# Two-layer sparse graph convolution, session attention pooling and item scoring for recommendation

A Trainium2 kernel in raw Bass, and a series of changes to it. Each change is traced through the code, then its result is given.

Two rounds of a sparse product are run over chunks of 512 edges: ACT copies column indices into `cur`, Pool gathers rows into the eight slots of `ring`, SP turns `gathered` into `chunks_landed`, DVE builds weighted one-hot matrices, and PE multiplies them into four PSUM banks. DVE adds each bank to a 128-row block of `sumA` or `sumB` and squares the block for its row norms. Norms are scaled out on DVE and ACT, the two layers and `E` are averaged with additions on DVE and Pool, and the result is stored and, with its rows normalized, transposed into `graphT`. Session loops then gather sequence rows, apply tanh and sigmoid gates, pool them and score each session against all items. Ordering between engines, and between dependent DVE instructions, is by counted semaphores.

## The inputs

The reference program's inputs, by name, type and shape:

~~~text
r_items: int32 [1024, 50]
r_inputs: int32 [1024, 50]
r_alias_inputs: int32 [1024, 50]
L0_rec_adj_row: int32 [200000]
L0_rec_adj_col: int32 [200000]
L0_rec_adj_val: float32 [200000]
L0_rec_E: float32 [12500, 128]
L0_rec_pos_emb: float32 [50, 128]
L0_rec_w1: float32 [256, 128]
L0_rec_w2: float32 [128, 1]
L0_rec_glu1_w: float32 [128, 128]
L0_rec_glu1_b: float32 [128]
L0_rec_glu2_w: float32 [128, 128]
~~~

## The kernel

This version passes the check below. Parts that the changes do not touch are left out, as marked.

~~~python
from contextlib import ExitStack
import concourse.bass as bass
from concourse import mybir
ALU = mybir.AluOpType
ACT = mybir.ActivationFunctionType
AX_X = mybir.AxisListType.X
F32 = mybir.dt.float32
I32 = mybir.dt.int32
P = 128
LAYERS = 2
BLOCK = 128
TPC = 4
SLOTS = 8
BANKS = 4
UNROLL = 8
NOWHERE = 1 << 20
STAGES = 4
NC = 512
W_K = 12.0
EPS = 1e-12
def rec_kernel(nc, items, inputs, alias, adj_row, adj_col, adj_val, E, pos_emb, w1, w2, glu1_w, glu1_b, glu2_w, out):
    N, D = E.shape
    B, L = items.shape
    NNZ = adj_row.shape[0]
    FULL = NNZ // P
    REST = NNZ - FULL * P
    CHUNKS_E = -(-NNZ // (P * TPC))
    NB = -(-N // BLOCK)
    NP = NB * BLOCK
    STEPS = CHUNKS_E + NB - 1
    TC = -(-NNZ // (P * P))
    SC = -(-STEPS // P)
    LAPS = CHUNKS_E // SLOTS
    KB = B // P
    GS = [4] * (L // 4) + ([L % 4] if L % 4 else [])
    NG = len(GS)
    NCH = -(-N // NC)
    PAIRS = -(-NCH // 2)
    USES = [len(range(i, PAIRS, STAGES)) for i in range(STAGES)]
    C0 = 2
    SHARE = [0] * C0 + [NCH // (NG - C0) + (i < NCH % (NG - C0)) for i in range(NG - C0)]
    CHUNKS = [list(range(sum(SHARE[:g]), sum(SHARE[:g + 1]))) for g in range(NG)]
    LOOPS = STEPS // UNROLL
    FT = FULL % P
    assert 0 < REST < P and LOOPS * UNROLL == STEPS and D == P and TC * P >= CHUNKS_E * TPC
    assert FT and UNROLL % BANKS == 0 and UNROLL % 2 == 0 and L <= LOOPS and 2 * (LOOPS - NB // 2) >= 0
    h1_dram = nc.dram_tensor("h1_dram", (NP, D), F32, kind="Internal").ap()
    graph_dram = nc.dram_tensor("graph_dram", (NP, D), F32, kind="Internal").ap()
    with ExitStack() as ctx:
        def sb(name, shape, dt=F32):
            return ctx.enter_context(nc.sbuf_tensor(name, shape, dt))
        def sem(name):
            return ctx.enter_context(nc.semaphore(name))
        def pb(name, shape):
            return ctx.enter_context(nc.psum_tensor(name, shape, F32))
        sumA = sb("sumA", [P, NB, BLOCK])
        sumB = sb("sumB", [P, NB, BLOCK])
        seq = sb("seq", [P, 2, L, D])
        share3 = sb("share3", [P, 5 * SC * P])
        share1 = sb("share1", [P, max(STAGES * 2 * NC, (SLOTS + 2) * TPC * D)])
        ring = share1[:, 0:SLOTS * TPC * D]
        onehot = share1[:, SLOTS * TPC * D:(SLOTS + 2) * TPC * D].rearrange("p (s t f) -> p s t f", s=2, t=TPC)
        stage = share1[:, 0:STAGES * 2 * NC].rearrange("p (s f) -> p s f", s=STAGES)
        share2 = sb("share2", [P, max(3 * TC * P, 8 * NC)])
        rowT = share2[:, 0:TC * P]
        valT = share2[:, TC * P:2 * TC * P]
        colT = share2[:, 2 * TC * P:3 * TC * P].bitcast(I32)
        z = share2[:, 0:2 * NC].rearrange("p (s f) -> p s f", s=2)
        gate = share2[:, 2 * NC:4 * NC].rearrange("p (s f) -> p s f", s=2)
        x_sum = share2[:, 4 * NC:5 * NC]
        sess_sum = share2[:, 5 * NC:6 * NC].rearrange("p (j d) -> p j d", d=D)
        xT = share2[:, 6 * NC:8 * NC].rearrange("p (s f) -> p s f", s=2)
        slot_at = share3[0:1, 1 * SC * P:2 * SC * P].bitcast(I32)
        need_of = share3[0:1, 2 * SC * P:3 * SC * P].bitcast(I32)
        col_at = share3[0:1, 3 * SC * P:4 * SC * P].bitcast(I32)
        sum_at = share3[0:1, 4 * SC * P:5 * SC * P].bitcast(I32)
        free_at = sb("free_at", [1, SLOTS + CHUNKS_E], I32)
        first_row = share3[:, 0:SC * P]
        rel = sb("rel", [P, 2, TPC])
        cur = sb("cur", [P, SLOTS * TPC], I32)
        ident = sb("ident", [P, P])
        scol_i = sb("scol_i", [P, SC], I32)
        scol = sb("scol", [P, SC])
        ccol = sb("ccol", [P, SC])
        bcol = sb("bcol", [P, SC])
        ssq = sb("ssq", [P, NB])
        nrm = sb("nrm", [P, NB])
        inv = sb("inv", [P, NB])
        cur_seq = sb("cur_seq", [P, 2, L], I32)
        rcnt = sb("rcnt", [P, KB])
# ... lines 91 to 218 left out
        CH = 14
        CB = NB // CH
        assert CB * CH == NB and LOOPS <= L + CH
        HELPED = [c % 3 == 1 for c in range(CH)]
        def piece(rows, c):
            return rows[:, c * CB:(c + 1) * CB, :]
        def piece_flat(rows, c):
            return piece(rows, c).rearrange("p b f -> p (b f)")
        def nth(c):
            return HELPED[:c].count(HELPED[c])
        def chunks(eng, body):
            with eng.Fori(0, LAPS) as lap:
                for i in range(SLOTS):
                    body(lap * SLOTS + i, lap, i)
            for i in range(CHUNKS_E - LAPS * SLOTS):
                body(LAPS * SLOTS + i, LAPS, i)
        def sessions(body):
            def run(eng):
                body(0, 0, 0)
                body(1, 0, 1)
                with eng.Fori(1, KB // 2) as j:
                    body(j * 2, j, 0)
                    body(j * 2 + 1, j, 1)
            return run
        def laps(body):
            def run(eng):
                body(0, 0, 0, (True, False, False))
                body(1, 0, 1, (True, True, False))
                with eng.Fori(1, KB // 2) as j:
                    body(j * 2, j, 0, (True, True, True))
                    body(j * 2 + 1, j, 1, (True, True, True))
                body(KB, KB // 2, 0, (False, True, True))
                body(KB + 1, KB // 2, 1, (False, False, True))
            return run
        def wait(eng, s, count):
            if not (isinstance(count, int) and count <= 0):
                eng.wait_ge(s, count)
        def width(c):
            return min(NC, N - c * NC)
        def score_slot(kap, par, c):
            return (NCH * par + c) % 2, kap * NCH + (NCH * par + c) // 2
        TABLES, TABLES_F = [], []
# ... lines 261 to 267 left out
        def _(sp):
            sp.wait_ge(pads_made, 3)
            for f, arr in enumerate((adj_col, adj_row, adj_val)):
                a = arr if f < 2 else arr.bitcast(I32)
                full = (TC - 1) * P * P
                sp.dma_start(tiles_sb[:, f, 0:TC - 1, :], a[0:full].rearrange("(k p e) -> p k e", p=P, e=P)).then_inc(edges_landed[f], 16)
                sp.dma_start(tiles_sb[0:FT, f, TC - 1, :], a[full:FULL * P].rearrange("(p e) -> p e", e=P)).then_inc(edges_landed[f], 16)
                sp.dma_start(tiles_sb[FT:FT + 1, f, TC - 1, 0:REST], a[FULL * P:NNZ].rearrange("(a e) -> a e", a=1)).then_inc(edges_landed[f], 16)
            for i, arr in enumerate((items, inputs, alias)):
                sp.dma_start(ids_i[:, i, :, :], arr.rearrange("(k p) l -> p k l", p=P)).then_inc(ids_landed, 16)
            sp.dma_start(w1_sb[:], w1.rearrange("(a p) d -> p a d", p=P)).then_inc(weights_landed, 16)
            sp.dma_start(w2_row[:], w2.rearrange("d a -> a d").to_broadcast([P, D])).then_inc(weights_landed, 16)
            sp.dma_start(glu_sb[:, 0, :], glu1_w).then_inc(weights_landed, 16)
            sp.dma_start(glu_sb[:, 1, :], glu2_w).then_inc(weights_landed, 16)
            sp.dma_start(b1_row[:], glu1_b.rearrange("(a d) -> a d", a=1).to_broadcast([P, D])).then_inc(weights_landed, 16)
            sp.dma_start(pos_sb, pos_emb).then_inc(weights_landed, 16)
            def landed(rnd):
                def body(c, lap, slot):
                    sp.wait_ge(gathered[slot], (lap + 1) * (16 * TPC) + rnd * (16 * TPC * (LAPS + (slot < CHUNKS_E % SLOTS))))
                    sp.nop(nofuse=True).then_inc(chunks_landed, 1)
                chunks(sp, body)
            landed(0)
            for c in range(CH):
                sp.wait_ge(rows_ready[HELPED[c]], nth(c) + 1)
                sp.dma_start(h1_dram[c * CB * BLOCK:(c + 1) * CB * BLOCK, :].rearrange("(j p) d -> p j d", p=P),
                             sumA[:, c * CB:(c + 1) * CB, :]).then_inc(h_stored, 16)
            sp.wait_ge(e_pad, 1)
            whole = (NB - 1) * P
            sp.dma_start(e_rows[:, 0:whole].rearrange("p (j d) -> p j d", d=D), E[0:whole, :].rearrange("(j p) d -> p j d", p=P))\
                .then_inc(e_landed, 16)
            sp.dma_start(e_rows[0:N - whole, whole:whole + D], E[whole:N, :]).then_inc(e_landed, 16)
            landed(1)
            for c in range(CH):
                if HELPED[c]:
                    sp.wait_ge(rows_ready[2], nth(c) + 1)
                else:
                    sp.wait_ge(rows_ready[0], HELPED.count(False) + nth(c) + 1)
                sp.dma_start(graph_dram[c * CB * BLOCK:(c + 1) * CB * BLOCK, :].rearrange("(j p) d -> p j d", p=P),
                             sumA[:, c * CB:(c + 1) * CB, :]).then_inc(g_stored, 16)
            def store(k, kap, par):
                for u in range(PAIRS):
                    cs = [c for c in (2 * u, 2 * u + 1) if c < NCH]
                    for c in cs:
                        bank, before = score_slot(kap, par, c)
                        sp.wait_ge(scores_out[bank], before + 2)
                        sp.nop(nofuse=True)
                    n0, n1 = cs[0] * NC, min(N, (cs[-1] + 1) * NC)
                    sp.dma_start(out[bass.ds(k * P, P), n0:n1], stage[:, u % STAGES, 0:n1 - n0]).then_inc(stored[u % STAGES], 16)
            for i in range(STAGES):
                sp.nop(nofuse=True).then_inc(stored[i], 16)
            sessions(store)(sp)
            for i in range(STAGES):
                sp.wait_ge(stored[i], 16 * USES[i] * KB + 16)
        @block.gpsimd
        def _(pool):
            pool.memset(tiles_sb[:, 0, TC - 1, :], 0).then_inc(pads_made, 1)
            pool.memset(tiles_sb[:, 1, TC - 1, :], NOWHERE).then_inc(pads_made, 1)
            pool.memset(tiles_sb[:, 2, TC - 1, :], 0).then_inc(pads_made, 1)
            pool.memset(ident[:], 0.0).then_inc(ident_zero, 1)
            pool.wait_ge(ident_zero, 1)
            pool.affine_select(out=ident[:], in_=ident[:], compare_op=ALU.not_equal, fill=1.0, base=0,
                               pattern=[[-1, P]], channel_multiplier=1).then_inc(ident_made, 1)
            pool.memset(last_one, 0.0).then_inc(ident_zero, 1)
            pool.wait_ge(ident_zero, 2)
            pool.affine_select(out=last_one, in_=last_one, compare_op=ALU.not_equal, fill=1.0, base=-(P - 1),
                               pattern=[[0, P]], channel_multiplier=1).then_inc(last_made, 1)
            pool.iota(chunk_no, pattern=[[1, CHUNKS_E]], base=0, channel_multiplier=0).then_inc(iotas_made, 1)
            pool.iota(stage_no, pattern=[[1, SC * P]], base=0, channel_multiplier=0).then_inc(iotas_made, 1)
            pool.iota(scol_i[:], pattern=[[P, SC]], base=0, channel_multiplier=1).then_inc(iotas_made, 1)
            pool.iota(iota_i, pattern=[[1, BLOCK]], base=0, channel_multiplier=0).then_inc(iotas_made, 1)
            pool.memset(sumA[:], 0.0).then_inc(sumA_zero, 1)
            for rnd in range(LAYERS):
                src = E if rnd == 0 else h1_dram
                if rnd == 1:
                    pool.wait_ge(h_stored, 16 * CH)
                def body(c, lap, slot):
                    pool.wait_ge(idx_ready, c + (rnd * CHUNKS_E + 1))
                    pool.nop(nofuse=True)
                    for t in range(TPC):
                        at = slot * TPC + t
                        pool.indirect_dma_start(ring[:, at * D:(at + 1) * D], None, src[:, :],
                                                bass.IndirectOffsetOnAxis(ap=cur[:, at:at + 1], axis=0)).then_inc(gathered[slot], 16)
                chunks(pool, body)
            for c in range(CH):
                if HELPED[c]:
                    pool.wait_ge(scaled, nth(c) + 1)
                    pool.tensor_tensor(piece_flat(sumA, c), piece_flat(sumA, c), piece_flat(sumB, c), ALU.add).then_inc(rows_ready[2], 1)
            pool.wait_ge(g_stored, 16 * CH)
            pool.wait_ge(seq_idx_ready, 1)
            def gather(k, kap, par):
                wait(pool, x_ready, (k - 1) * NG)
                pool.tensor_copy(cur_seq[:, par, :], seq_idx[:, bass.ds(k * L, L)]).then_inc(cur_seq_made, 1)
                pool.wait_ge(cur_seq_made, k + 1)
                pool.nop(nofuse=True)
                for g in range(NG):
                    if not (isinstance(k, int) and k < 2):
                        pool.wait_ge(sess_added, (k - 2) * NG + g + 1)
                    pool.nop(nofuse=True)
                    for l in range(4 * g, 4 * g + GS[g]):
                        pool.indirect_dma_start(seq[:, par, l, :], None, graph_dram[:, :],
                                                bass.IndirectOffsetOnAxis(ap=cur_seq[:, par, l:l + 1], axis=0)).then_inc(seq_landed[par][g], 16)
            sessions(gather)(pool)
        @block.scalar
        def _(act):
            act.wait_ge(iotas_made, 4)
            act.activation(iota_ps, iota_i, ACT.Copy).then_inc(iota_ready, 1)
            for m, (dst, k, w) in enumerate(TABLES):
                if m % 2 == 1:
                    act.wait_ge(tile_T, m + 1)
                    act.activation(dst[:, k * P:k * P + w], ps_tab[:, 1, 0:w], ACT.Copy).then_inc(tile_out[1], 1)
            act.wait_ge(tile_out[0], 2)
            act.wait_ge(tile_out[1], 2)
            for rnd in range(LAYERS):
                if rnd == 0:
                    for c in range(SLOTS):
                        act.activation(cur[:, c * TPC:(c + 1) * TPC], colT[:, c * TPC:(c + 1) * TPC], ACT.Copy).then_inc(idx_ready, 1)
                    act.wait_ge(stage_tables, 1)
                def body(c, lap, slot):
                    free = act.value_load(free_at[0:1, bass.ds(c, 1)], min_val=0, max_val=STEPS)
                    act.wait_ge(steps_done, free + (rnd * STEPS + DONE0))
                    act.activation(cur[:, slot * TPC:(slot + 1) * TPC], colT[:, bass.ds(c * TPC, TPC)], ACT.Copy).then_inc(idx_ready, 1)
                if rnd == 0:
                    with act.Fori(1, LAPS) as lap:
                        for i in range(SLOTS):
                            body(lap * SLOTS + i, lap, i)
                    for i in range(CHUNKS_E - LAPS * SLOTS):
                        body(LAPS * SLOTS + i, LAPS, i)
                else:
                    chunks(act, body)
                act.wait_ge(squared, (rnd + 1) * STEPS + 1)
                act.activation(nrm[:], ssq[:], ACT.Sqrt).then_inc(nrm_made, 1)
                act.wait_ge(inv_made, rnd + 1)
                acc = (sumA, sumB)[rnd]
                for c in range(CH):
                    if HELPED[c]:
                        for j in range(c * CB, (c + 1) * CB):
                            t = act.activation(acc[:, j, :], acc[:, j, :], ACT.Copy, scale=inv[:, j:j + 1])
                        t.then_inc((rows_ready[1], scaled)[rnd], 1)
            for c in range(CH):
                if HELPED[c]:
                    act.wait_ge(rows_ready[2], nth(c) + 1)
                else:
                    act.wait_ge(rows_ready[0], HELPED.count(False) + nth(c) + 1)
                act.activation(piece_flat(sumB, c), piece_flat(sumA, c), ACT.Square).then_inc(graph_sq, 1)
            act.wait_ge(graph_ssq, CH)
            act.activation(nrm[:], ssq[:], ACT.Sqrt).then_inc(graph_nrm, 1)
            for q in range(1, NCH, 2):
                act.wait_ge(graph_T, q + 1)
                w = min(4, NB - 4 * q) * P
                act.activation(graphT[:, q * NC:q * NC + w], ps_big[:, q % 4, 0:w], ACT.Copy).then_inc(graph_out[1], 1)
            def evacuate(k, kap, par, c):
                bank, before = score_slot(kap, par, c)
                if bank == 1:
                    act.wait_ge(scored, k * NCH + c + 1)
                    u = c // 2
                    act.wait_ge(stored[u % STAGES], (k * USES[u % STAGES] + u // STAGES) * 16 + 16)
                    act.activation(stage[:, u % STAGES, c % 2 * NC:c % 2 * NC + width(c)], ps_s[:, 1, 0:width(c)], ACT.Copy)\
                        .then_inc(scores_out[1], 1)
            def turned(k, par, g):
                n = k * NG + g
                act.wait_ge(x_ready, n + 1)
                wait(act, w_ready, n - 1)
                wait(act, x_added, n - 1)
                w = GS[g] * P
                act.activation(xT[:, (par + g) % 2, 0:w], ps_x[:, (par + g) % 2, 0:w], ACT.Copy).then_inc(x_copied, 1)
            def bend(k, g):
                n = k * NG + g
                act.wait_ge(w_ready, n + 1)
                wait(act, g_ready, n - NG + 1)
                for j in range(GS[g]):
                    l = 4 * g + j
                    t = act.activation(nh[:, l * P:(l + 1) * P], ps_w[:, j * P:(j + 1) * P], ACT.Tanh,
                                       bias=posW[:, L - 1 - l:L - l])
                t.then_inc(tanh_done, 1)
            def squash(k, par, g):
                n = k * NG + g
                act.wait_ge(z_made, n + 1)
                wait(act, beta_made, n - 1)
                w = GS[g] * P
                act.activation(gate[:, (par + g) % 2, 0:w], z[:, (par + g) % 2, 0:w], ACT.Sigmoid).then_inc(gate_made, 1)
            def root(k):
                act.wait_ge(sess_ssq, k + 1)
                act.activation(sess_n[:, 1:2], sess_n[:, 0:1], ACT.Sqrt).then_inc(sess_nrm, 1)
# ... lines 451 to 470 left out
        def _(pe):
            pe.wait_ge(ident_made, 1)
            for m, (dst, k, w) in enumerate(TABLES):
                f = TABLES_F[m]
                pe.wait_ge(tile_f, f + 1)
                if m >= 2:
                    pe.wait_ge(tile_out[m % 2], m // 2)
                for i in range(w // P):
                    t = pe.transpose(ps_tab[:, m % 2, i * P:(i + 1) * P], tiles_sb[:, f, k + i, :].bitcast(F32), ident[:])
                t.then_inc(tile_T, 1)
            pe.wait_ge(last_made, 1)
            for i in range(2):
                pe.wait_ge(tile_out[i], len(TABLES[i::2]))
            pe.matmul(ps_big[:, 0, 0:CHUNKS_E], last_one, rowT[:, TPC - 1:CHUNKS_E * TPC:TPC], start=True, stop=True).then_inc(last_rows, 1)
            for k in range(SC):
                pe.wait_ge(spread_made, k + 1)
# ... lines 487 to 496 left out
            for rnd in range(LAYERS):
                with pe.Fori(0, LOOPS) as r:
                    for i in range(UNROLL):
# ... lines 500 to 502 left out
                        pe.wait_ge(onehot_made, s + (rnd * (STEPS + 1) + 1))
                        pe.wait_ge(chunks_landed, need + rnd * CHUNKS_E)
                        pe.wait_ge(added, s + (rnd * STEPS + 1))
                        for t in range(TPC):
                            mm = pe.matmul(ps_big[:, i % BANKS, 0:D], onehot[:, i % 2, t, :], ring[:, bass.ds(at + t * D, D)],
                                           start=(t == 0), stop=(t == TPC - 1))
                        mm.then_inc(steps_done, 1)
            pe.wait_ge(g_stored, 16 * CH)
            for q in range(NCH):
                if q >= 4:
                    pe.wait_ge(graph_out[q % 2], q // 2 - 1)
                for i in range(min(4, NB - 4 * q)):
                    j = 4 * q + i
                    if j % (CB) == 0:
                        pe.wait_ge(graph_unit, j // (CB) + 1)
                    t = pe.transpose(ps_big[:, q % 4, i * P:(i + 1) * P], sumB[:, j, :], ident[:])
                t.then_inc(graph_T, 1)
            pe.wait_ge(graph_out[0], -(-NCH // 2))
            pe.wait_ge(graph_out[1], NCH // 2)
            def turn(k, kap, par, g):
                n = k * NG + g
                pe.wait_ge(seq_landed[par][g], (kap + 1) * (GS[g] * 16))
                wait(pe, x_copied, n - 1)
                for j in range(GS[g]):
                    t = pe.transpose(ps_x[:, (par + g) % 2, j * P:(j + 1) * P], seq[:, par, 4 * g + j, :], ident[:])
                t.then_inc(x_ready, 1)
            def product(k, par, g):
                n = k * NG + g
                pe.wait_ge(x_copied, n + 1)
                wait(pe, tanh_done, n)
                w = GS[g] * P
                pe.matmul(ps_w[:, 0:w], w1_sb[:, 1, :], xT[:, (par + g) % 2, 0:w], start=True, stop=True).then_inc(w_ready, 1)
            def hidden(k):
                pe.wait_ge(hs_ready, k + 1)
                pe.matmul(hg_ps, hsT, gluT[:, 1, :], start=True, stop=True).then_inc(hg_ready, 1)
            def gates(k, par, g):
                n = k * NG + g
                pe.wait_ge(tanh_done, n + 1)
                wait(pe, z_made, n - 1)
                for j in range(GS[g]):
                    l = 4 * g + j
                    t = pe.matmul(ps_g[:, (par + g) % 2, j * P:(j + 1) * P], nh[:, l * P:(l + 1) * P], gluT[:, 0, :],
                                  start=True, stop=True)
                t.then_inc(g_ready, 1)
            def turn_sel(k, weighs):
                pe.wait_ge(sel_ready, k + 1)
                if weighs:
                    pe.wait_ge(hg_copied, k + 2)
                pe.transpose(selT_ps, sel, ident[:]).then_inc(selT_ready, 1)
            def score(k, kap, par, c):
                if c == 0:
                    pe.wait_ge(selT_copied, k + 1)
                bank, before = score_slot(kap, par, c)
                pe.wait_ge(scores_out[bank], before + 1)
                pe.matmul(ps_s[:, bank, 0:width(c)], selT, graphT[:, c * NC:c * NC + width(c)], start=True, stop=True)\
                    .then_inc(scored, 1)
# ... lines 559 to 578 left out
        def _(dve):
            links = [0]
            def link(ins):
                links[0] += 1
                ins.then_inc(prep, 1)
                dve.wait_ge(prep, links[0])
# ... lines 585 to 589 left out
            for m, (dst, k, w) in enumerate(TABLES):
                if m % 2 == 0:
                    dve.wait_ge(tile_T, m + 1)
                    dve.tensor_copy(dst[:, k * P:k * P + w], ps_tab[:, 0, 0:w]).then_inc(tile_out[0], 1)
            dve.wait_ge(last_rows, 1)
            link(dve.tensor_copy(key_i, ps_big[:, 0, 0:CHUNKS_E]))
# ... lines 596 to 600 left out
            link(dve.tensor_scalar(free_at[:, SLOTS:], key[0:1, :], 1.0, None, ALU.add))
            link(dve.tensor_copy(scol[:], scol_i[:]))
            for k in range(SC):
                link(dve.tensor_scalar(junk, key, scol[:, k:k + 1], 0.0, ALU.is_lt, ALU.add, accum_out=ccol[:, k:k + 1]))
            link(dve.tensor_tensor(bcol[:], scol[:], ccol[:], ALU.subtract))
            link(dve.memset(spread, 1.0))
            for k in range(SC):
                dve.tensor_scalar(spread[:, k, :], spread[:, k, :], bcol[:, k:k + 1], None, ALU.mult).then_inc(spread_made, 1)
            dve.wait_ge(blocks_ready, 1)
            row = ps_big[0:1, 1, 0:SC * P]
            link(dve.tensor_scalar(first_row, ps_big[:, 1, 0:SC * P], float(BLOCK), None, ALU.mult))
            link(dve.tensor_scalar(sum_at, row, float(BLOCK), None, ALU.mult))
            link(dve.tensor_tensor(chunk_i, stage_no[0:1, :], row, ALU.subtract))
            link(dve.tensor_scalar(need_of, chunk_i, 1.0, None, ALU.add))
            link(dve.tensor_scalar(col_at, chunk_i, float(TPC), None, ALU.mult))
            link(dve.tensor_scalar(chunk_i, chunk_i, SLOTS - 1, None, ALU.bitwise_and))
            link(dve.tensor_scalar(slot_at, chunk_i, float(TPC * D), None, ALU.mult))
            dve.memset(tick[:, 0:1], 0.0).then_inc(stage_tables, 1)
            dve.wait_ge(tile_out[1], len(TABLES[1::2]))
            dve.wait_ge(iota_ready, 1)
            dve.wait_ge(weights_T, 1)
            dve.tensor_copy(posT[:], ps_misc[:, 0:L])
            dve.tensor_copy(gluT[:].rearrange("p a d -> p (a d)"), ps_misc[:, 64:64 + 2 * P]).then_inc(weights_out, 1)
            dve.wait_ge(pos_product, 1)
            dve.tensor_copy(posW[:], ps_misc[:, 0:L])
            dve.wait_ge(sumA_zero, 1)
            dve.memset(tick[:, 0:1], 0.0).then_inc(added, ADD0)
            dve.wait_ge(ids_landed, 48)
            link(dve.tensor_scalar(items_f[:], ids_i[:, 0, :, :], float(N - 1), 0.0, ALU.min, ALU.max))
            link(dve.tensor_scalar(mask, ids_i[:, 1, :, :].rearrange("p k l -> p (k l)"), 0.0, None, ALU.not_equal))
            link(dve.tensor_reduce(rcnt[:], mask.rearrange("p (k l) -> p k l", l=L), AX_X, ALU.add))
            link(dve.reciprocal(rcnt[:], rcnt[:]))
            link(dve.tensor_copy(alias_f[:], ids_i[:, 2, :, :].rearrange("p k l -> p (k l)")))
            dve.tensor_copy(iota50, iota_i[:, 0:L]).then_inc(picked, 1)
            dve.memset(tick[:, 1:2], 0.0).then_inc(squared, 1)
            dve.memset(tick[:, 0:1], 0.0).then_inc(steps_done, DONE0)
            def pick_items(l):
                for k in range(KB):
                    dve.wait_ge(picked, l * KB + k + 1)
                    at = k * L + l
                    dve.scalar_tensor_tensor(out=pick, in0=iota50, scalar=alias_f[:, bass.ds(at, 1)], in1=items_f[:, k, :],
                                             op0=ALU.is_equal, op1=ALU.mult, accum_out=seq_idx_f[:, bass.ds(at, 1)]).then_inc(picked, 1)
            def clear(r):
                rows = sumB[:].rearrange("p b f -> p (b f)")[:, bass.ds((r - L) * (CB * BLOCK), CB * BLOCK)]
                dve.tensor_scalar(rows, rowT[:, 0:CB * BLOCK], 0.0, None, ALU.mult).then_inc(zeroed, 1)
            for rnd in range(LAYERS):
                acc = (sumA, sumB)[rnd]
                accf = acc[:].rearrange("p b f -> p (b f)")
                def square(s, b):
                    dve.wait_ge(added, s + (rnd * STEPS + ADD0 + 1))
                    dve.wait_ge(squared, s + (rnd * STEPS + 1))
                    rows = accf[:, bass.ds(b, BLOCK)]
                    dve.scalar_tensor_tensor(out=sq_junk, in0=rows, scalar=1.0, in1=rows, op0=ALU.mult, op1=ALU.mult,
                                             accum_out=ssq[:, bass.ds(b >> (BLOCK.bit_length() - 1), 1)]).then_inc(squared, 1)
                def make_onehot(s, i, between=None):
                    col = dve.value_load(col_at[0:1, bass.ds(s, 1)], min_val=0, max_val=CHUNKS_E * TPC)
                    dve.wait_ge(steps_done, s + (rnd * STEPS + 1 + DONE0 - 2))
                    dve.tensor_scalar(rel[:, i % 2, :], rowT[:, bass.ds(col, TPC)], first_row[:, bass.ds(s, 1)], None,
                                      ALU.subtract).then_inc(rel_made, 1)
                    if between:
                        between()
                    dve.wait_ge(rel_made, s + (rnd * (STEPS + 1) + 1))
                    for t in range(TPC):
                        ins = dve.tensor_scalar(onehot[:, i % 2, t, :], iota_ps, rel[:, i % 2, t:t + 1], valT[:, bass.ds(col + t, 1)],
                                                ALU.is_equal, ALU.mult)
                    ins.then_inc(onehot_made, 1)
                def body(r, extra):
                    b = None
                    for i in range(UNROLL):
                        s = r * UNROLL + i
                        before = (lambda s=s - 1, b=b: square(s, b)) if i else None
                        make_onehot(s + 1, i + 1, before)
                        b = dve.value_load(sum_at[0:1, bass.ds(s, 1)], min_val=0, max_val=(NB - 1) * BLOCK)
                        dve.wait_ge(steps_done, s + (rnd * STEPS + 1 + DONE0))
                        dve.wait_ge(added, s + (rnd * STEPS + ADD0))
                        dve.wait_ge(squared, s + (rnd * STEPS + 1))
                        dst = accf[:, bass.ds(b, BLOCK)]
                        dve.tensor_tensor(dst, dst, ps_big[:, i % BANKS, 0:D], ALU.add).then_inc(added, 1)
                    extra(r)
                    square(s, b)
                def nothing(r):
                    pass
                def add_e(r):
                    dve.wait_ge(e_landed, 32)
                    at = (r - (LOOPS - NB // 2)) * (2 * D)
                    dst = sumA[:].rearrange("p b f -> p (b f)")[:, bass.ds(at, 2 * D)]
                    dve.tensor_tensor(dst, dst, e_rows[:, bass.ds(at, 2 * D)], ALU.add).then_inc(added_e, 1)
                    dve.wait_ge(added_e, (r - (LOOPS - NB // 2)) * 2 + 1)
                    dve.tensor_scalar(dst, dst, 1.0 / (LAYERS + 1), None, ALU.mult).then_inc(added_e, 1)
                make_onehot(0, 0)
                if rnd == 0:
                    with dve.Fori(0, L) as r:
                        body(r, pick_items)
                    with dve.Fori(L, LOOPS) as r:
                        body(r, clear)
                    for c in range(LOOPS - L, CH):
                        clear(L + c)
                    dve.wait_ge(zeroed, CH)
                    dve.wait_ge(picked, KB * L + 1)
                    link(dve.tensor_scalar(seq_idx_f, seq_idx_f, float(1 - NP), None, ALU.add))
                    link(dve.tensor_tensor(seq_idx_f, seq_idx_f, mask, ALU.mult))
                    link(dve.tensor_scalar(seq_idx[:], seq_idx_f, float(NP - 1), None, ALU.add))
                    dve.memset(tick[:, 0:1], 0.0).then_inc(seq_idx_ready, 1)
                else:
                    with dve.Fori(0, LOOPS - NB // 2) as r:
                        body(r, nothing)
                    with dve.Fori(LOOPS - NB // 2, LOOPS) as r:
                        body(r, add_e)
                    dve.wait_ge(added_e, NB // 2 * 2)
                if rnd == 0:
                    dve.memset(e_rows[:, (NB - 1) * D:NB * D], 0.0).then_inc(e_pad, 1)
                dve.wait_ge(nrm_made, rnd + 1)
                dve.tensor_scalar(nrm[:], nrm[:], EPS, (1.0, LAYERS + 1.0)[rnd], ALU.max, ALU.mult).then_inc(tail_v, 1)
                dve.wait_ge(tail_v, rnd + 1)
                dve.reciprocal(inv[:], nrm[:]).then_inc(inv_made, 1)
                dve.wait_ge(inv_made, rnd + 1)
                for c in range(CH):
                    if HELPED[c]:
                        continue
                    if rnd == 0:
                        ins = dve.tensor_tensor(piece(acc, c), piece(acc, c),
                                                inv[:, c * CB:(c + 1) * CB].unsqueeze(2).to_broadcast([P, CB, BLOCK]), ALU.mult)
                    else:
                        for j in range(c * CB, (c + 1) * CB):
                            dst = sumA[:, j, :]
                            ins = dve.scalar_tensor_tensor(out=dst, in0=acc[:, j, :], scalar=inv[:, j:j + 1], in1=dst,
                                                           op0=ALU.mult, op1=ALU.add)
                    ins.then_inc(rows_ready[0], 1)
            for c in range(CH):
                w = CB * BLOCK
                dve.wait_ge(graph_sq, c + 1)
                dve.tensor_reduce(ssq[:, c * CB:(c + 1) * CB],
                                  sumB[:, c * CB:(c + 1) * CB, :], AX_X, ALU.add).then_inc(graph_ssq, 1)
            dve.wait_ge(graph_nrm, 1)
            dve.tensor_scalar(nrm[:], nrm[:], EPS, None, ALU.max).then_inc(tail_v, 1)
            dve.wait_ge(tail_v, LAYERS + 1)
            dve.reciprocal(inv[:], nrm[:]).then_inc(tail_v, 1)
            dve.wait_ge(tail_v, LAYERS + 2)
            for j in range(NB):
                ins = dve.tensor_scalar(sumB[:, j, :], sumA[:, j, :], inv[:, j:j + 1], None, ALU.mult)
                if (j + 1) % (CB) == 0:
                    ins.then_inc(graph_unit, 1)
            for q in range(0, NCH, 2):
                dve.wait_ge(graph_T, q + 1)
                w = min(4, NB - 4 * q) * P
                dve.tensor_copy(graphT[:, q * NC:q * NC + w], ps_big[:, q % 4, 0:w]).then_inc(graph_out[0], 1)
            def add_x(k, par, g):
                n = k * NG + g
                dve.wait_ge(x_copied, n + 1)
                w = GS[g] * P
                x = xT[:, (par + g) % 2, 0:w]
                if g == 0:
                    wait(dve, hs_ready, k)
                    dve.tensor_copy(x_sum, x).then_inc(x_added, 1)
                else:
                    dve.wait_ge(x_added, n)
                    dve.tensor_tensor(x_sum[:, 0:w], x_sum[:, 0:w], x, ALU.add).then_inc(x_added, 1)
            def mean(k):
                dve.wait_ge(x_added, (k + 1) * NG)
                dve.tensor_reduce(hsT, x_sum.rearrange("p (j b) -> p b j", b=P), AX_X, ALU.add).then_inc(hs_ready, 1)
            def share(k):
                dve.wait_ge(hg_ready, k + 1)
                wait(dve, z_made, k * NG)
                dve.scalar_tensor_tensor(out=hg, in0=hg_ps, scalar=rcnt[:, bass.ds(k, 1)], in1=b1_row[:],
                                         op0=ALU.mult, op1=ALU.add).then_inc(hg_copied, 1)
                dve.wait_ge(hg_copied, k + 1)
            def add_z(k, par, g):
                n = k * NG + g
                w = GS[g] * P
                dve.wait_ge(g_ready, n + 1)
                wait(dve, gate_made, n - 1)
                dve.tensor_tensor(z[:, (par + g) % 2, 0:w].rearrange("p (j b) -> p j b", b=P),
                                  ps_g[:, (par + g) % 2, 0:w].rearrange("p (j b) -> p j b", b=P),
                                  hg.unsqueeze(1).to_broadcast([P, GS[g], P]), ALU.add).then_inc(z_made, 1)
            def weigh(k, par, g):
                n = k * NG + g
# ... lines 777 to 797 left out
            def session(k):
                dve.wait_ge(sess_added, (k + 1) * NG)
                wait(dve, sel_ready, k)
                dve.tensor_reduce(sess, sess_sum.rearrange("p j d -> p d j"), AX_X, ALU.add).then_inc(sess_made, 1)
                dve.wait_ge(sess_made, k + 1)
                dve.scalar_tensor_tensor(out=sess_sq, in0=sess, scalar=1.0, in1=sess, op0=ALU.mult, op1=ALU.mult,
                                         accum_out=sess_n[:, 0:1]).then_inc(sess_ssq, 1)
            def select(k):
                dve.wait_ge(sess_nrm, k + 1)
                dve.tensor_scalar(sess_n[:, 2:3], sess_n[:, 1:2], EPS, None, ALU.max).then_inc(sel_chain, 1)
                dve.wait_ge(sel_chain, k * 2 + 1)
                dve.reciprocal(sess_n[:, 3:4], sess_n[:, 2:3]).then_inc(sel_chain, 1)
                dve.wait_ge(sel_chain, k * 2 + 2)
                dve.tensor_scalar(sel, sess, sess_n[:, 3:4], W_K, ALU.mult, ALU.mult).then_inc(sel_ready, 1)
            def selected(k):
                dve.wait_ge(selT_ready, k + 1)
                dve.tensor_copy(selT, selT_ps).then_inc(selT_copied, 1)
            def evacuate(k, kap, par, c):
                bank, before = score_slot(kap, par, c)
                if bank == 0:
                    dve.wait_ge(scored, k * NCH + c + 1)
                    u = c // 2
                    dve.wait_ge(stored[u % STAGES], (k * USES[u % STAGES] + u // STAGES) * 16 + 16)
                    dve.tensor_copy(stage[:, u % STAGES, c % 2 * NC:c % 2 * NC + width(c)], ps_s[:, 0, 0:width(c)])\
                        .then_inc(scores_out[0], 1)
# ... lines 823 to 845 left out
            dve.wait_ge(graph_out[1], NCH // 2)
            dve.memset(tick[:, 0:1], 0.0).then_inc(scores_out[0], 1)
            nc.disable_value_cache = True
            laps(lap)(dve)
_INS = ['r_items', 'r_inputs', 'r_alias_inputs', 'L0_rec_adj_row', 'L0_rec_adj_col', 'L0_rec_adj_val', 'L0_rec_E',
        'L0_rec_pos_emb', 'L0_rec_w1', 'L0_rec_w2', 'L0_rec_glu1_w', 'L0_rec_glu1_b', 'L0_rec_glu2_w']
_OUTS = [((1024, 12500), 'float32')]
def kernel(**inputs):
# ... lines 854 to 859 left out
    for name in _INS:
        a = _np.ascontiguousarray(inputs[name])
        arrays[f"in_{name}_dram"] = a
        args.append(nc.dram_tensor(f"in_{name}_dram", a.shape, _mybir.dt.from_np(a.dtype), kind="ExternalInput").ap())
    for i, (shape, dtype) in enumerate(_OUTS):
        dt = _mybir.dt.from_np(_np.dtype(dtype))
        args.append(nc.dram_tensor(f"out_{i}_dram", shape, dt, kind="ExternalOutput").ap())
# ... lines 867 to 870 left out
~~~

## The check

Each version is built for the chip and then run in the instruction-level simulator with its race detector on. The run must end, and the outputs must be finite and agree with the reference within bounds. A version can fail by a data race (a PSUM bank conflict among them), a semaphore race, a deadlock, NaN or inf, wrong values, a read of memory that it has not written, or a refusal by the build. The simulator fills memory that was never written with NaN and refuses most reads of bytes that still belong to an earlier tile.

## Change 1, to the kernel above

~~~diff
--- before.py
+++ after.py
@@ -371,6 +371,9 @@
         def _(act):
             act.wait_ge(iotas_made, 4)
             act.activation(iota_ps, iota_i, ACT.Copy).then_inc(iota_ready, 1)
+            act.wait_ge(tile_out[0], 1)
+            for c in range(SLOTS):
+                act.activation(cur[:, c * TPC:(c + 1) * TPC], colT[:, c * TPC:(c + 1) * TPC], ACT.Copy).then_inc(idx_ready, 1)
             for m, (dst, k, w) in enumerate(TABLES):
                 if m % 2 == 1:
                     act.wait_ge(tile_T, m + 1)
~~~

The change adds to the scalar engine's stream, after the write of `iota_ps`, a wait on `tile_out[0]` and a copy of the first `SLOTS` chunks of `colT` into `cur`, each incrementing `idx_ready`. Two things are to be checked: whether `tile_out[0]` at 1 covers the columns of `colT` that are read, and whether `idx_ready` at `c + 1` means that chunk `c`'s indices are in `cur`.

`tile_out[0]` first rises with DVE's copy for `m = 0`, which follows PE's first transpose group and, in the printed lines, needs nothing from ACT, so the wait can be met. The copies read columns 0 to 31 of `colT`. The outcome does not turn on those columns but on the count.

`SLOTS` is 8, so the added copies raise `idx_ready` to 8. Pool's round 0 waits `c + (rnd * CHUNKS_E + 1)`, which is 1 for chunk 0, and then issues four indirect DMAs that read `cur[:, 0:4]` and complete on `gathered[0]`. The old loop under `if rnd == 0:` still stands. After waits on `tile_T` and for both `tile_out` semaphores at 2, ACT writes `cur[:, 0:4]` again. No ACT wait there covers `gathered[0]`, so this write and Pool's read of `cur` are unordered.

Where the added copies read finished columns, the rewrite stores equal indices and leaves the contents of `cur` unchanged. The second fault does change what is gathered: sixteen increments stand for eight chunks, so Pool's wait for 9 lets chunk 8 use chunk 0's indices. It is met later, because the ninth increment comes from the racing write.

Verdict: it fails with a data race.

Result: the version failed with a data race.

~~~text
RaceCondition: Single-core race (core 0)
WRITE(cur) without proper synchronization with prior op READ(cur) that updates gathered0 to 16, but this WRITE only waited on gathered0 >= 0.
Prior Instruction I-680 :  PL DMACopy out=[dt.float32@share1_set:[[5120, 128], [1, 128]]] in=[dt.float32@in_L0_rec_E_dram_set:[[128, 12500], [1, 128]], dt.int32@cur_set:[[32, 128], [1, 1]], R[Pool_last_index_678]] queue=qPoolDynamic mode=Copy oob_is_err=True cce_op=AluOpType.bypass single_packet=False ant_dge_precooked=False  update:S[gathered0]+=16
Current Instruction I-1956 : ACT Activation wait:S[tile_out_a]>=2 out=[dt.int32@cur_set:[[32, 128], [1, 4]]] in=[dt.int32@share2_set+3328:[[4992, 128], [1, 4]], 0, 1, 0] func=ActivationFunctionType.Copy  update:S[idx_ready]++1
~~~

## Change 2, to the kernel above

~~~diff
--- before.py
+++ after.py
@@ -664,13 +664,17 @@
                         ins = dve.tensor_scalar(onehot[:, i % 2, t, :], iota_ps, rel[:, i % 2, t:t + 1], valT[:, bass.ds(col + t, 1)],
                                                 ALU.is_equal, ALU.mult)
                     ins.then_inc(onehot_made, 1)
+                    return col
                 def body(r, extra):
                     b = None
                     for i in range(UNROLL):
                         s = r * UNROLL + i
                         before = (lambda s=s - 1, b=b: square(s, b)) if i else None
-                        make_onehot(s + 1, i + 1, before)
-                        b = dve.value_load(sum_at[0:1, bass.ds(s, 1)], min_val=0, max_val=(NB - 1) * BLOCK)
+                        after = make_onehot(s + 1, i + 1, before)
+                        if i == 0:
+                            col = dve.value_load(col_at[0:1, bass.ds(s, 1)], min_val=0, max_val=CHUNKS_E * TPC)
+                        b = (s * BLOCK - col * (BLOCK // TPC)).with_bounds(min_val=0, max_val=(NB - 1) * BLOCK)
+                        col = after
                         dve.wait_ge(steps_done, s + (rnd * STEPS + 1 + DONE0))
                         dve.wait_ge(added, s + (rnd * STEPS + ADD0))
                         dve.wait_ge(squared, s + (rnd * STEPS + 1))
~~~

The change computes the block offset `b` from `s` and the column offset that `make_onehot` loads, instead of loading it from `sum_at`. Two things are to be checked: whether `s * BLOCK - col * (BLOCK // TPC)` equals `sum_at` at every step `s`, and whether `b` keeps its value until the delayed `square` uses it, after the next `make_onehot` has loaded its own column.

`stage_no` is an iota from 0, so entry `s` holds `s`. `chunk_i` is `stage_no` minus `row`, `col_at` is `chunk_i` times `TPC`, taken before the `bitwise_and`, and `sum_at` is `row` times `BLOCK`. `BLOCK // TPC` is 32, so `s * 128 - 4 * (s - row) * 32` is `128 * row`, which is `sum_at`; these small integers are exact. The `col` used is the one for `s`: at `i == 0` it is loaded from `col_at` at `s`, and afterwards it is the return of the preceding `make_onehot(s + 1, ...)`, whose argument was the present `s`.

The delayed `square` receives `b` through the lambda default `b=b`, bound before Python rebinds `b` or `col`. The next `make_onehot` loads a further value and writes no earlier one; the kernel above already held its loaded `b` across that same load. `r` is constant until the trip ends, and the last `square(s, b)` runs inside `body`. The column loaded for step `STEPS` is never used in `b`, since each trip reloads at `i == 0`. The same blocks are added and squared under unchanged waits.

Verdict: it passes the check.

Result: the version passed the check.

## Change 3, to the kernel above

~~~diff
--- before.py
+++ after.py
@@ -699,8 +699,10 @@
                     dve.wait_ge(picked, KB * L + 1)
                     link(dve.tensor_scalar(seq_idx_f, seq_idx_f, float(1 - NP), None, ALU.add))
                     link(dve.tensor_tensor(seq_idx_f, seq_idx_f, mask, ALU.mult))
-                    link(dve.tensor_scalar(seq_idx[:], seq_idx_f, float(NP - 1), None, ALU.add))
-                    dve.memset(tick[:, 0:1], 0.0).then_inc(seq_idx_ready, 1)
+                    dve.tensor_scalar(seq_idx[:], seq_idx_f, float(NP - 1), None, ALU.add).then_inc(seq_idx_ready, 1)
+                    with dve.Fori(L, LOOPS) as r:
+                        body(r, clear)
+                    dve.wait_ge(zeroed, CH)
                 else:
                     with dve.Fori(0, LOOPS - NB // 2) as r:
                         body(r, nothing)
~~~

The change lets the write of `seq_idx` increment `seq_idx_ready` in place of a memset, and adds after it a `Fori(L, LOOPS)` loop of `body(r, clear)` and a wait on `zeroed`. Two things are to be checked: whether `seq_idx_ready` rises only once `seq_idx` is complete, and whether each step of the first round runs exactly once, as the counts of `onehot_made`, `added` and `squared` assume.

`seq_idx_f` reaches its last write through two `link` calls, each followed by a wait on `prep`. The `tensor_scalar` that writes `seq_idx[:]` carries the increment itself, so `seq_idx_ready` rises when that write completes, and Pool waits for 1. This place holds.

The two existing loops already run trips 0 to `LOOPS - 1`, and the added loop runs trips `L` to `LOOPS - 1` again. By then `rel_made` stands at `STEPS + 1`: one from `make_onehot(0, 0)` and one per step. The first repeated call is `make_onehot(s + 1, 1)` with `s = 8 * L`. It writes `rel[:, 1, :]`, has no `between`, and waits for `8 * L + 2`, which old increments already satisfy. The next instruction reads `rel[:, 1, 0:1]` as its scalar with nothing ordering it behind the write.

The Trainium skill's page "VectorE: DVE Perf Modes" states that its drain does not make such a same-engine read safe. The repeated steps would also add whatever the PSUM banks then hold into `sumA`, but this read of `rel` precedes the first of those additions.

Verdict: it fails with a data race.

Result: the version failed with a data race.

~~~text
RaceCondition: Single-core race (core 0)
READ(rel) without proper synchronization with prior op WRITE(rel) which is DVE instruction #3885, but this READ is only synchronized with DVE instructions through #3883.
Prior Instruction I-7881 : DVE TensorScalarPtr out=[dt.float32@rel_set+4:[[8, 128], [1, 4]]] in=[dt.float32@share2_set:R[DVE_tmp_7884][[4992, 128], [1, 4]], dt.float32@share3_set:R[DVE_tmp_7890][[2560, 128], [1, 1]]] op0=AluOpType.subtract reverse0=False op1=AluOpType.bypass reverse1=False apply_transpose=False is_tensor_scalar_addr=False is_scalar_tensor_tensor=False is_tensor_tensor_scan=False negate_second_output=False  update:S[rel_made]++1
[cut]
~~~
